# A change to a kernel

A Trainium2 kernel in raw Bass. Each change is traced through the code before it is run; then its result is given, and at the end why.

## The inputs

From the reference program:

~~~python
kernel_name = 'mk_conv_seq_d2_conv_nchw256_r2_a0c261'
~~~

The reference program's inputs, by name, type and shape:

~~~text
x: float32 [8, 128, 64, 64]
L0_conv_sa_wq: float32 [128, 128]
L0_conv_sa_wk: float32 [128, 128]
L0_conv_sa_wv: float32 [128, 128]
L0_conv_sa_wf: float32 [128, 128]
L0_conv_sa_bf: float32 [128]
L0_conv_ca_wq: float32 [128, 128]
L0_conv_ca_wk: float32 [128, 128]
L0_conv_ca_wv: float32 [128, 128]
L0_conv_ca_wf: float32 [128, 128]
L0_conv_ca_bf: float32 [128]
L0_conv_ln_self_g: float32 [128]
L0_conv_ln_self_b: float32 [128]
L0_conv_ln_cross_g: float32 [128]
L0_conv_ln_cross_b: float32 [128]
L0_conv_ffn_w1: float32 [128, 512]
L0_conv_ffn_b1: float32 [512]
L0_conv_ffn_w2: float32 [512, 128]
L0_conv_ffn_b2: float32 [128]
L0_conv_ln_out_g: float32 [128]
L0_conv_ln_out_b: float32 [128]
L1_conv_weight: float32 [128, 128, 3, 3]
L1_conv_gamma: float32 [128]
L1_conv_beta: float32 [128]
~~~

## The kernel

This version passes the check below. Parts that the changes do not touch are left out, as marked.

~~~python
from contextlib import ExitStack
from collections import namedtuple
import concourse.bass as bass
from concourse import mybir
ALU = mybir.AluOpType
ACT = mybir.ActivationFunctionType
AX = mybir.AxisListType
F32 = mybir.dt.float32
F16 = mybir.dt.float16
BF16 = mybir.dt.bfloat16
IMAGES, C, H, W = 8, 128, 64, 64
WIN = 8
TOK = WIN * WIN
HEADS = 8
DH = C // HEADS
STRIPS = H // WIN
SW = WIN * W
PAIRS = SW // (2 * TOK)
DOWN = 4
LH = H // DOWN
LT = LH * LH
LPAIRS = LT // (2 * TOK)
STRIDE = WIN // DOWN
KP = LH - STRIDE + WIN
DF = 512
FB = DF // C
VC = 66
MAP = W + 2
TAPS = 9
EPS = 1e-5
QS = DH ** -0.5
CHUNK = 1024
CHUNKS = H * W // CHUNK
PER = STRIPS // 2
Unit = namedtuple("Unit", "kind half par no pairs body crosses image i")
def attention_conv(nc, x, wq, wk, wv, wf, bias_rows, gains, shifts, b1, w1, w2, convw, bn, consts, out):
    with ExitStack() as ctx:
        def sb(name, shape, dt=F32):
            return ctx.enter_context(nc.sbuf_tensor(name, shape, dt))
        def bank(name):
            return ctx.enter_context(nc.psum_tensor(name, [128, 512], F32))
        def sem(name):
            return ctx.enter_context(nc.semaphore(name))
        self_out = nc.dram_tensor("self_out", (IMAGES * STRIPS, C, SW), F32, kind="Internal").ap()
        ffn_out = nc.dram_tensor("ffn_out", (IMAGES, C, H * W), F32, kind="Internal").ap()
        wq_sb, wk_sb, wv_sb, wf_sb = (sb(n, [128, 2, C]) for n in ("wq_sb", "wk_sb", "wv_sb", "wf_sb"))
        w1_sb = sb("w1_sb", [128, DF])
        w2_sb = sb("w2_sb", [128, FB, C])
        b1_sb = sb("b1_sb", [128, FB])
        gain = sb("gain", [128, 3])
        shift = sb("shift", [128, 3])
        bn_sb = sb("bn_sb", [128, 2])
        convs = sb("convs", [128, TAPS, C], BF16)
        ident = sb("ident", [128, 128])
        headmask = sb("headmask", [128, 4])
        identb = sb("identb", [128, 128], BF16)
        ones2_f = sb("ones2_f", [2, 128])
        ones2 = sb("ones2", [2, 128], F16)
        brow_f = sb("brow_f", [1, 3 * C])
        brow_hi = sb("brow_hi", [1, 3 * C], F16)
        brow_lo = sb("brow_lo", [1, 3 * C], F16)
        brow = sb("brow", [2, 3, C], F16)
        half_neg = sb("half_neg", [128, PAIRS])
        eps = sb("eps", [128, PAIRS])
        xself = sb("xself", [128, 2, SW])
        xcross = sb("xcross", [128, 2, SW])
        xpatch = sb("xpatch", [128, 2, SW])
        xlow = sb("xlow", [128, LT])
        qc_hi = sb("qc_hi", [128, 8 * TOK], F16)
        qc_lo = sb("qc_lo", [128, 8 * TOK], F16)
        qm_hi = sb("qm_hi", [128, 2, 8, 4, TOK], F16)
        qm_lo = sb("qm_lo", [128, 2, 8, 4, TOK], F16)
        ks_hi = sb("ks_hi", [128, 2, 8, 2, TOK], F16)
        ks_lo = sb("ks_lo", [128, 2, 8, 2, TOK], F16)
# ... lines 75 to 101 left out
        smap = sb("smap", [128, MAP, MAP], BF16)
        yconv = sb("yconv", [128, IMAGES * H * W], F16)
        ystats = sb("ystats", [128, IMAGES * STRIPS, 6])
        bnv = sb("bnv", [128, 8])
        lastx = sb("lastx", [128, CHUNKS, CHUNK])
        lasty = sb("lasty", [128, 2, CHUNK])
        ps_proj, ps_hid, ps_max, ps_s, ps_o, ps_t, ps_y, ps_y2 = (
            bank(n) for n in ("ps_proj", "ps_hid", "ps_max", "ps_s", "ps_o", "ps_t", "ps_y", "ps_y2"))
        s_setup = sem("s_setup")
        s_brow = sem("s_brow")
        s_xself_in = [sem("s_xself_in0"), sem("s_xself_in1")]
        s_xcross = [sem("s_xcross0"), sem("s_xcross1")]
        s_self_stored = [sem("s_self_stored0"), sem("s_self_stored1")]
        s_x2_stored = [sem("s_x2_stored0"), sem("s_x2_stored1")]
        s_last_in = [sem(f"s_last_in{q}") for q in range(CHUNKS)]
        s_last_out = [sem(f"s_last_out{q}") for q in range(CHUNKS)]
        s_prep_v = sem("s_prep_v")
        s_prep_a = sem("s_prep_a")
        s_prep_g = sem("s_prep_g")
# ... lines 121 to 175 left out
        s_sum = sem("s_sum")
        def pair_at(units, n):
            for u in units:
                if u is None or n < u.pairs:
                    return None if u is None else (u, n)
                n -= u.pairs
        def head(do, u):
            do("queries", u)
            do("masks_hi", u)
            do("gather", u)
            do("keys", u)
            do("keys_lo", u)
            do("masks_lo", u)
            do("values", u)
            do("take_values", u)
            do("rough", u, 0)
            do("scores", u, 0)
            do("rough", u, 1)
        ends_mixed = {
            "cross": ({0: dict(beside=("turn", "residual"), behind=("project",)),
# ... lines 196 to 202 left out
        ends_narrow = {
# ... lines 204 to 208 left out
            "self": ({0: dict(beside=("turn",), behind=("project",)), 1: dict(close=("apply",)),
                      2: dict(first=("spread",)), 3: dict(beside=("pool",))},
                     {})}
        starts_mixed = {0: (("queries",), ("masks_hi",)), 1: (("keys",), ("keys_lo", "masks_lo")),
                        2: ((), ("values", "take_values"))}
        starts_narrow = {0: ((), ("queries", "masks_hi")), 1: (("keys",), ("keys_lo", "masks_lo")),
                         2: ((), ("values", "take_values"))}
        def run_unit(do, u, older, before, after, narrow):
            starts = starts_narrow if narrow else starts_mixed
            tables = ends_narrow if narrow else ends_mixed
            def ends(k, place):
                for unit_of, distance in ((older, 1), (before, 0)):
                    if unit_of is None:
                        continue
                    for stage in tables[unit_of.kind][distance].get(k, {}).get(place, ()):
                        if stage not in ("conv", "conv_stats"):
                            do(stage, unit_of)
                        elif not narrow and not (type(unit_of.i) is int and unit_of.i + unit_of.half == 0):
                            do(stage, unit_of, unit_of.i * 2 + (unit_of.half - 1))
                        elif narrow and unit_of.half == 1:
                            do(stage, unit_of, unit_of.i)
            for k in range(u.pairs):
                nxt = pair_at((u, after), k + 1)
                over = pair_at((u, after), k + 2)
                before_it, behind_it = starts.get(k, ((), ())) if after else ((), ())
                if nxt:
                    do("scores", *nxt)
                if over:
                    do("rough", *over)
                ends(k, "first")
                if after and k == 0:
                    do("gather", after)
                for stage in before_it:
                    do(stage, after)
                ends(k, "beside")
                do("weigh", u, k)
                ends(k, "close")
                for stage in behind_it:
                    do(stage, after)
                ends(k, "behind")
                if narrow and k == u.pairs - 1:
                    do("residual", u)
        def unit(kind, half, par, no, body, crosses, image, i):
            return Unit(kind, half, par, no, LPAIRS if kind == "low" else PAIRS, body, crosses, image, i)
        def strips_of_image(do, fori, units_at):
            def body(i):
                units = units_at(i)
                earlier = units_at(i - 1)[-2:] if not (type(i) is int and i == 0) else [None, None]
                later = units_at(i + 1)[0] if not (type(i) is int and i == PER - 1) else None
                row = earlier + units + [later]
                for n in range(2, len(row) - 1):
                    run_unit(do, row[n], row[n - 2], row[n - 1], row[n + 1], len(units) == 2)
            head(do, units_at(0)[0])
            body(0)
            with fori(0, PER - 2) as i:
                body(i + 1)
            body(PER - 1)
            return units_at(PER - 1)[-2:]
        def finish(do, older, last, low):
            if last.kind == "self":
                for stage in ("turn", "project", "apply", "spread", "pool"):
                    do(stage, last)
                ends = []
            elif low is not None:
                do("spread", older)
                do("pool", older)
# ... lines 275 to 277 left out
            else:
# ... lines 279 to 293 left out
                for strip in range(2 * PER - 2, STRIPS):
                    do("conv", last, strip)
                    do("conv_stats", last, strip)
                return
            def end():
                if ends:
                    do(ends.pop(0), last)
            do("make_low", low)
            do("queries", low)
            do("masks_hi", low)
            end()
            end()
            do("keys", low)
            do("keys_lo", low)
            do("masks_lo", low)
# ... lines 309 to 312 left out
            do("rough", low, 0)
            end()
            do("scores", low, 0)
            do("rough", low, 1)
            end()
            do("scores", low, 1)
            end()
            do("weigh", low, 0)
            end()
            do("weigh", low, 1)
            do("turn", low)
            do("residual", low)
            if last.kind == "cross":
                do("apply2", last)
            do("project", low)
            if last.kind == "cross":
                do("out", last)
                do("apply", low)
                do("conv", last, STRIPS - 2)
                do("spread", low)
                do("conv_stats", last, STRIPS - 2)
                do("conv", last, STRIPS - 1)
                do("pad_low", low)
                do("conv_stats", last, STRIPS - 1)
            else:
                for stage in ("apply", "spread", "pad_low"):
                    do(stage, low)
        def walk(fori, do):
            per_image = 2 * STRIPS + 1
            older, last = strips_of_image(do, fori, lambda i: [
                unit("self", h, h, i * 2 + h, i, 0, 0, i) for h in range(2)])
            low = unit("low", 0, 0, STRIPS, 0, 0, 0, 0)
            finish(do, older, last, low)
            with fori(0, IMAGES - 1) as n:
                def pairs_of_units(i):
                    no = n * per_image + (i * 4 + (STRIPS + 1))
                    bc = n * PER + i
                    return [unit("self" if u % 2 == 0 else "cross", u // 2, u % 2, no + u,
                                 bc + PER if u % 2 == 0 else bc, bc * 2 + u // 2, n, i) for u in range(4)]
                older, last = strips_of_image(do, fori, pairs_of_units)
                finish(do, older, last, unit("low", 0, 0, n * per_image + (3 * STRIPS + 1), n + 1,
                                             n * STRIPS + STRIPS, n, 0))
            older, last = strips_of_image(do, fori, lambda i: [
                unit("cross", h, h, i * 2 + (h + STRIPS + 1 + (IMAGES - 1) * per_image), i + (IMAGES - 1) * PER,
                     (i + (IMAGES - 1) * PER) * 2 + h, IMAGES - 1, i) for h in range(2)])
            finish(do, older, last, None)
        def out_follows(u):
            if u.kind == "low":
                return type(u.image) is not int
            return u.kind == "cross" and type(u.image) is int
        def convolved(u):
            if type(u.image) is int:
                return u.image * STRIPS + (2 * PER - 2 if type(u.i) is int and u.i * 2 + u.half == STRIPS - 1 else u.i)
            if type(u.i) is int and u.i == 0:
                return u.image * STRIPS
            return u.image * STRIPS + (u.i * 2 + (u.half - 1))
        def telling(stages):
            return lambda stage, *what: stages[stage](*what) if stage in stages else None
        def loads_after(u):
            if u.kind == "low" or (type(u.no) is int and u.no < 2):
                return None
            narrow = type(u.image) is int
            if type(u.i) is int and u.i == 0:
                return u.no - (1 if narrow else 2)
            return u.no - (1 if narrow else 3)
        def step(u):
            return PAIRS // u.pairs
        def pair_no(u, k):
            return u.no * PAIRS + k * step(u)
        def query_source(u):
            return xlow[:, :] if u.kind == "low" else (xself if u.kind == "self" else xcross)[:, u.half, :]
        def key_source(u):
            return xpatch[:, u.half, :] if u.kind == "cross" else query_source(u)
        def which(u):
            return 1 if u.kind == "cross" else 0
        block = ctx.enter_context(nc.Block())
        setup_loads = []
        for m in range(2):
            setup_loads += [(wq_sb[:, m, :], wq[m]), (wk_sb[:, m, :], wk[m]), (wv_sb[:, m, :], wv[m])]
            setup_loads += [(wf_sb[64 * h2:64 * h2 + 64, m, :], wf[m][h2]) for h2 in range(2)]
        setup_loads += [
            (w1_sb[:, :], w1), (w2_sb[:, :, :], w2.rearrange("(b f) n -> f b n", b=FB)), (b1_sb[:, :], b1),
            (gain[:, :], gains), (shift[:, :], shifts), (bn_sb[:, :], bn), (ident[:, :], consts[:, 0:128]),
            (headmask[:, :], consts[:, 128:132]), (half_neg[:, :], consts[:, 132:136]),
            (eps[:, :], consts[:, 264:268]),
            (ones2_f[:, :], consts[0:2, 136:264]), (brow_f[:, :], bias_rows),
            (hid[:, 0:3, :].rearrange("p a b -> p (a b)")[:, 0:TAPS * C], convw)]
        @block.sync
        def _(sp):
            for to, src in setup_loads[0::2]:
                sp.dma_start(to, src).then_inc(s_setup, 16)
            sp.wait_ge(s_prep_v, 2)
            for part, src in ((0, brow_hi), (1, brow_lo)):
                sp.dma_start(brow[part:part + 1, :, :], src[:, :].rearrange("p (a c) -> p a c", a=3)
                             ).then_inc(s_brow, 16)
            def load_tokens(u):
                strip = bass.ds(u.body * 2 + u.half, 1)
                if loads_after(u) is not None:
                    sp.wait_ge(s_resid, loads_after(u))
                if u.kind == "self":
                    sp.dma_start(xself[:, u.half, :], x[strip, :, :].rearrange("a c t -> (a c) t")
                                 ).then_inc(s_xself_in[u.half], 16)
                if u.kind == "cross":
                    sp.wait_ge(s_self_stored[u.half], u.body * 16 + 16)
                    sp.dma_start(xcross[:, u.half, :], self_out[strip, :, :].rearrange("a c t -> (a c) t")
                                 ).then_inc(s_xcross[u.half], 16)
            walk(nc.sync.Fori, telling({"queries": load_tokens}))
            for h in range(2):
                sp.wait_ge(s_x2_stored[h], 16 * IMAGES * PER)
            def chunk(dram, image, q):
                return dram[bass.ds(image, 1), :, q * CHUNK:(q + 1) * CHUNK].rearrange("a c t -> (a c) t")
            def load(image, q):
                sp.wait_ge(s_last_out[q], image * 16)
                sp.dma_start(lastx[:, q, :], chunk(ffn_out, image, q)).then_inc(s_last_in[q], 16)
            def store(image, q):
                sp.wait_ge(s_sum, image * CHUNKS + q + 1)
                sp.dma_start(chunk(out, image, q), lastx[:, q, :]).then_inc(s_last_out[q], 16)
            for q in range(CHUNKS):
                load(0, q)
            with nc.sync.Fori(0, IMAGES - 1) as i:
                for q in range(CHUNKS + 1):
                    if q < CHUNKS:
                        store(i, q)
                    if q:
                        load(i + 1, q - 1)
            for q in range(CHUNKS):
                store(IMAGES - 1, q)
            for q in range(CHUNKS):
                sp.wait_ge(s_last_out[q], 16 * IMAGES)
        @block.tensor
        def _(pe):
            mm = nc.tensor.matmul
            def project(u, kind):
                w = (wq_sb if kind == "q" else wk_sb)[:, which(u), :]
                src = (query_source(u) if kind == "q" else key_source(u)).rearrange(
                    "c (p w t) -> c p w t", w=2, t=TOK)
                n = u.pairs * TOK
                for g in range(2):
                    for win in range(2):
                        last = mm(ps_proj[64 * win:64 * win + 64, g * n:(g + 1) * n], w[:, 64 * g:64 * g + 64],
                                  src[:, :, win, :], start=True, stop=True, skip_group_check=True)
                last.then_inc(s_q if kind == "q" else s_k, 1)
            def project_q(u):
                if u.kind == "self":
                    pe.wait_ge(s_xself_in[u.half], u.body * 16 + 16)
                elif u.kind == "cross":
                    pe.wait_ge(s_xcross[u.half], u.body * 16 + 16)
                else:
                    pe.wait_ge(s_xlow, u.body + 1)
                pe.wait_ge(s_proj_free, u.no * 3)
                project(u, "q")
            def project_k(u):
                if u.kind == "cross":
                    pe.wait_ge(s_xpatch, u.body * 2 + (u.half + 1))
                pe.wait_ge(s_proj_free, u.no * 3 + 1)
                project(u, "k")
            def project_v(u):
                pe.wait_ge(s_proj_free, u.no * 3 + 2)
                src = key_source(u)
                for p in range(u.pairs):
                    last = mm(ps_proj[:, C * p:C * p + C], src[:, C * p:C * p + C], wv_sb[:, which(u), :],
                              start=True, stop=True, skip_group_check=True)
                last.then_inc(s_v, 1)
            def rough_scores(u, k):
# ... lines 477 to 485 left out
                last.then_inc(s_max, step(u))
            def scores(u, k):
                ps = ps_s
                pe.wait_ge(s_exp, pair_no(u, k))
# ... lines 490 to 516 left out
            def turn_heads(u):
                pe.wait_ge(s_on, u.no * PAIRS + PAIRS)
                pe.wait_ge(s_xt_out, u.no)
                pe.wait_ge(s_sign, u.crosses - 1 if out_follows(u) else u.crosses)
                for p in range(u.pairs):
                    last = mm(ps_t[:, C * p:C * p + C], onorm[:, u.par, p, :], ident[:, :], is_transpose=True,
                              start=True, stop=True, skip_group_check=True)
                last.then_inc(s_ot, 1)
            def residual(ps, pairs, src, bias):
                for p in range(pairs):
                    mm(ps[:, C * p:C * p + C], src[:, C * p:C * p + C], ident[:, :], is_transpose=True,
                       start=(p == 0), stop=False, skip_group_check=True)
                for p in range(pairs):
                    last = mm(ps[:, C * p:C * p + C], ones2[:, :], brow[:, bias, :], start=False, stop=False,
                              skip_group_check=True)
                return last
            def attention_residual(u):
                pe.wait_ge(s_xn, pair_no(u, 0))
                residual(ps_y, u.pairs, query_source(u), which(u)).then_inc(s_resid, 1)
            def project_out(u):
                pe.wait_ge(s_oT, u.no + 1)
                for p in range(u.pairs):
                    last = mm(ps_y[:, C * p:C * p + C], oT[:, C * p:C * p + C], wf_sb[:, which(u), :],
                              start=False, stop=True, skip_group_check=True)
                last.then_inc(s_y, 1)
            def turn_tokens(src, pairs, normalised, count_at, done):
                for p in range(pairs):
                    pe.wait_ge(normalised, count_at(p))
                    last = mm(ps_t[:, C * p:C * p + C], src[:, C * p:C * p + C], ident[:, :], is_transpose=True,
                              start=True, stop=True, skip_group_check=True)
                last.then_inc(done, 1)
            def spread(u):
                pe.wait_ge(s_sign, u.crosses)
                turn_tokens(xn, u.pairs, s_xn, lambda p: pair_no(u, p) + step(u), s_xt)
            def hidden(u, b):
                if b == 0:
                    pe.wait_ge(s_xt_out, u.no + 1)
                    pe.wait_ge(s_yconv, convolved(u))
                pe.wait_ge(s_relu, u.crosses * FB + b)
                if b < FB:
                    mm(ps_hid[:, :], w1_sb[:, C * b:C * b + C], xf[:, :], start=True, stop=True,
                       skip_group_check=True).then_inc(s_hid, 1)
                if b == 0:
                    pe.wait_ge(s_xn2, u.crosses * PAIRS)
                    residual(ps_y2, PAIRS, xf, 2)
                else:
# ... lines 563 to 567 left out
            def turn_out(u):
                turn_tokens(xn2, PAIRS, s_xn2, lambda p: u.crosses * PAIRS + p + 1, s_xt2)
            def conv(u, strip):
                pe.wait_ge(s_sign, u.image * STRIPS + (strip + (1 if type(strip) is int and strip == STRIPS - 1 else 2)))
                pe.wait_ge(s_relu, u.crosses * FB + FB)
                pe.wait_ge(s_yconv, u.image * STRIPS + strip)
                for t in range(TAPS):
                    dy, dx = t // 3, t % 3
# ... lines 576 to 578 left out
                last.then_inc(s_conv, 1)
            pe.wait_ge(s_setup, 16 * len(setup_loads))
            pe.wait_ge(s_brow, 16 * 2)
            pe.wait_ge(s_prep_v, 3)
            pe.wait_ge(s_prep_a, 1)
            pe.wait_ge(s_prep_g, 2)
# ... lines 585 to 593 left out
        def _(act):
            activation = nc.scalar.activation
            def take_q(u):
                act.wait_ge(s_q, u.no + 1)
                a = 2 * u.pairs
                activation(qc_hi[:, 0:a * TOK], ps_proj[:, 0:a * TOK], ACT.Identity, scale=QS).then_inc(s_qhi, 1)
            def mask_q_hi(u):
                a = 2 * u.pairs
                act.wait_ge(s_qhi, u.no + 1)
                for h in range(4):
                    last = activation(qm_hi[:, u.par, 0:a, h, :],
                                      qc_hi[:, 0:a * TOK].rearrange("p (a t) -> p a t", a=a), ACT.Identity,
                                      scale=headmask[:, h:h + 1])
                last.then_inc(s_qm_hi, 1)
            def take_k(u):
                act.wait_ge(s_k, u.no + 1)
                a = 2 * u.pairs
                for win in range(2):
                    r = slice(64 * win, 64 * win + 64)
                    last = activation(ks_hi[r, u.par, 0:a, win, :],
                                      ps_proj[r, 0:a * TOK].rearrange("p (a t) -> p a t", a=a), ACT.Identity)
                last.then_inc(s_khi, 1)
            def take_v(u):
                act.wait_ge(s_v, u.no + 1)
                a = 4 * u.pairs
                for win in range(2):
                    r = slice(64 * win, 64 * win + 64)
                    last = activation(vb_hi[r, u.par, 0:a, 32 * win:32 * win + 32],
                                      ps_proj[r, 0:a * 32].rearrange("p (a t) -> p a t", a=a), ACT.Identity)
                last.then_inc(s_vhi, 1)
            def exponentials(u, k):
                act.wait_ge(s_s, pair_no(u, k) + step(u))
                activation(prob[:, k % 2, :], ps_s[:, :], ACT.Exp)
                activation(prob_hi[:, k % 2, :], ps_s[:, :], ACT.Exp).then_inc(s_exp, step(u))
# ... lines 628 to 637 left out
            def take_output(u):
                act.wait_ge(s_xt, u.no + 1)
                if u.kind == "self":
                    act.wait_ge(s_self_stored[u.half], u.body * 16)
                    act.wait_ge(s_colsum, u.body * 2 + u.half)
                    to = xa[:, u.half, :]
                elif u.kind == "cross":
                    to = xf[:, :]
                else:
                    act.wait_ge(s_kv0, u.body)
                    to = low_out[:, :]
                m = which(u)
                activation(to, ps_t[:, 0:u.pairs * C], ACT.Identity, bias=shift[:, m:m + 1],
                           scale=gain[:, m:m + 1]).then_inc(s_xt_out, 1)
            def store_self(u):
                act.wait_ge(s_xt_out, u.no + 1)
                act.dma_start(self_out[bass.ds(u.body * 2 + u.half, 1), :, :].rearrange("a c t -> (a c) t"),
                              xa[:, u.half, :]).then_inc(s_self_stored[u.half], 16)
            def take_hidden(u, b):
                act.wait_ge(s_hid, u.crosses * FB + b + 1)
                activation(hid[:, b, :], ps_hid[:, :], ACT.Relu, bias=b1_sb[:, b:b + 1]).then_inc(s_relu, 1)
            def take_out(u):
                act.wait_ge(s_xt2, u.crosses + 1)
                act.wait_ge(s_x2_stored[u.half], u.body * 16)
                src = ps_t[:, :].rearrange("p (v r w) -> p v r w", v=WIN, r=WIN)
                activation(x2[:, u.half, :].rearrange("p (r v w) -> p v r w", r=WIN, v=WIN), src, ACT.Identity,
                           bias=shift[:, 2:3], scale=gain[:, 2:3]).then_inc(s_x2, 1)
                act.wait_ge(s_conv, u.image * STRIPS)
                rows = smap[:, bass.ds(u.i * 2 * WIN + (u.half * WIN + 1), WIN), 1:1 + W]
                activation(rows.rearrange("p r (v w) -> p v r w", v=WIN), src, ACT.Sign,
                           bias=shift[:, 2:3], scale=gain[:, 2:3]).then_inc(s_sign, 1)
                act.wait_ge(s_x2, u.crosses + 1)
                act.dma_start(ffn_out[bass.ds(u.image, 1), :, bass.ds(u.i * 2 * SW + u.half * SW, SW)
                                      ].rearrange("a c t -> (a c) t"),
                              x2[:, u.half, :]).then_inc(s_x2_stored[u.half], 16)
            def take_conv(u, strip):
                act.wait_ge(s_conv, u.image * STRIPS + (strip + 1))
                activation(yconv[:, bass.ds(u.image * H * W + strip * SW, SW)], ps_hid[:, :], ACT.Identity
                           ).then_inc(s_yconv, 1)
            for to, src in setup_loads[1::2]:
                act.dma_start(to, src).then_inc(s_setup, 16)
            act.wait_ge(s_setup, 16 * len(setup_loads))
            activation(convs[:, :, :].rearrange("p a b -> p (a b)"),
                       hid[:, 0:3, :].rearrange("p a b -> p (a b)")[:, 0:TAPS * C], ACT.Sign).then_inc(s_prep_a, 1)
            act.wait_ge(s_prep_v, 3)
            act.wait_ge(s_prep_g, 2)
            act.wait_ge(s_prep_a, 1)
# ... lines 685 to 691 left out
            with nc.scalar.Fori(0, IMAGES) as i:
                for q in range(CHUNKS):
                    act.wait_ge(s_sum, i * CHUNKS + (q - 1) if q else i * CHUNKS)
                    activation(lasty[:, q % 2, :], yconv[:, bass.ds(i * H * W + q * CHUNK, CHUNK)], ACT.Identity,
                               bias=bnv[:, 6:7], scale=bnv[:, 4:5]).then_inc(s_affine, 1)
        @block.vector
        def _(dve):
            v = nc.vector
            def split_q(u):
                dve.wait_ge(s_qhi, u.no + 1)
                a = 2 * u.pairs
                v.scalar_tensor_tensor(out=qc_lo[:, 0:a * TOK], in0=ps_proj[:, 0:a * TOK], scalar=QS,
                                       in1=qc_hi[:, 0:a * TOK], op0=ALU.mult, op1=ALU.subtract
                                       ).then_inc(s_proj_free, 1)
            def mask_q_lo(u):
                a = 2 * u.pairs
                dve.wait_ge(s_proj_free, u.no * 3 + 1)
                for h in range(4):
                    last = v.tensor_scalar(qm_lo[:, u.par, 0:a, h, :],
                                           qc_lo[:, 0:a * TOK].rearrange("p (a t) -> p a t", a=a),
                                           headmask[:, h:h + 1], None, ALU.mult)
                last.then_inc(s_qm_lo, 1)
            def split_k(u):
                dve.wait_ge(s_khi, u.no + 1)
                a = 2 * u.pairs
                for win in range(2):
                    r = slice(64 * win, 64 * win + 64)
                    last = v.tensor_tensor(ks_lo[r, u.par, 0:a, win, :],
                                           ps_proj[r, 0:a * TOK].rearrange("p (a t) -> p a t", a=a),
                                           ks_hi[r, u.par, 0:a, win, :], ALU.subtract)
                last.then_inc(s_proj_free, 1)
# ... lines 723 to 731 left out
            def maxima(u, k):
                dve.wait_ge(s_max, pair_no(u, k) + step(u))
                v.tensor_reduce(negmax[:, k % 2, :], ps_max[:, :].rearrange("p (a t) -> p a t", t=TOK), AX.X,
                                ALU.max, negate=True).then_inc(s_neg, step(u))
            def normalise(u, k):
                dve.wait_ge(s_pv, pair_no(u, k) + step(u))
# ... lines 738 to 757 left out
            def norm_apply(ps, to, mean_var, factor, pairs, count, rstd_done, done, by):
                dve.wait_ge(rstd_done, count)
                for p in range(pairs):
                    v.tensor_scalar(to[:, C * p:C * p + C], ps[:, C * p:C * p + C], mean_var[:, p, 0:1],
                                    factor[:, p:p + 1], ALU.subtract, ALU.mult).then_inc(done, by)
            def stats_of(u):
                norm_stats(ps_y, stats, mv, u.pairs, s_y, u.no + 1, s_stats, s_mv)
            def apply_to(u):
                norm_apply(ps_y, xn, mv, rstd, u.pairs, u.no + 1, s_rstd, s_xn, step(u))
            def stats2_of(u):
                norm_stats(ps_y2, stats2, mv2, PAIRS, s_y2, u.crosses + 1, s_stats2, s_mv2)
            def apply2_to(u):
                norm_apply(ps_y2, xn2, mv2, rstd2, PAIRS, u.crosses + 1, s_rstd2, s_xn2, 1)
            def pool(u):
                strip = u.body * 2 + u.half
                dve.wait_ge(s_xt_out, u.no + 1)
# ... lines 774 to 780 left out
            def make_low(low):
                dve.wait_ge(s_pooled, low.body * STRIPS + STRIPS)
                q = LH // WIN
                for wi in range(q):
                    last = v.tensor_scalar(
                        xlow[:, :].rearrange("p (a b s t) -> p a b s t", a=q, b=q, s=4)[:, wi, :, :, :],
                        low_sum[:, 4 * wi:4 * wi + 4, :].rearrange("p s (b t) -> p b s t", b=q),
                        1.0 / (DOWN * DOWN), None, ALU.mult)
                last.then_inc(s_xlow, 1)
            def pad_low(low):
                dve.wait_ge(s_xt_out, low.no + 1)
                dve.wait_ge(s_xpatch, low.body * STRIPS)
                q = LH // WIN
                for wi in range(q):
# ... lines 795 to 801 left out
                last.then_inc(s_kv0, 1)
                dve.wait_ge(s_kv0, low.body + 1)
                v.tensor_copy(kvpad[:, 0:LH, LH:KP], kvpad[:, 0:LH, 0:KP - LH]).then_inc(s_kv1, 1)
                dve.wait_ge(s_kv1, low.body + 1)
                v.tensor_copy(kvpad[:, LH:KP, :], kvpad[:, 0:KP - LH, :]).then_inc(s_kv, 1)
            def conv_stats(u, strip):
                dve.wait_ge(s_yconv, u.image * STRIPS + (strip + 1))
                v.bn_stats(ystats[:, bass.ds(u.image * STRIPS + strip, 1), :].rearrange("p a b -> p (a b)"),
                           yconv[:, bass.ds(u.image * H * W + strip * SW, SW)]).then_inc(s_ystats, 1)
            dve.wait_ge(s_setup, 16 * len(setup_loads))
            v.tensor_copy(brow_hi[:, :], brow_f[:, :]).then_inc(s_prep_v, 1)
            dve.wait_ge(s_prep_v, 1)
            v.tensor_tensor(brow_lo[:, :], brow_f[:, :], brow_hi[:, :], ALU.subtract).then_inc(s_prep_v, 1)
            v.tensor_copy(ones2[:, :], ones2_f[:, :])
            v.tensor_copy(identb[:, :], ident[:, :])
            v.memset(ks_hi[:, :, :, :, :], 0.0)
            v.memset(ks_lo[:, :, :, :, :], 0.0).then_inc(s_prep_v, 1)
            dve.wait_ge(s_prep_v, 3)
            dve.wait_ge(s_prep_g, 2)
            walk(nc.vector.Fori, telling({
                "queries": split_q, "masks_lo": mask_q_lo, "keys_lo": split_k,
                "take_values": split_v, "rough": maxima, "weigh": normalise, "project": stats_of,
                "apply": apply_to, "hidden4": stats2_of, "apply2": apply2_to, "pool": pool, "make_low": make_low,
                "pad_low": pad_low, "conv_stats": conv_stats}))
            dve.wait_ge(s_ystats, IMAGES * STRIPS)
            v.bn_aggr(bnv[:, 0:2], ystats[:, :, :].rearrange("p a b -> p (a b)")).then_inc(s_bn, 1)
            dve.wait_ge(s_bnr, 2)
            v.tensor_tensor(bnv[:, 4:5], bnv[:, 3:4], bn_sb[:, 0:1], ALU.mult).then_inc(s_bnab, 1)
            dve.wait_ge(s_bnab, 1)
            v.tensor_tensor(bnv[:, 5:6], bnv[:, 0:1], bnv[:, 4:5], ALU.mult).then_inc(s_bnab, 1)
            dve.wait_ge(s_bnab, 2)
            v.tensor_tensor(bnv[:, 6:7], bn_sb[:, 1:2], bnv[:, 5:6], ALU.subtract).then_inc(s_bnab, 1)
            with nc.vector.Fori(0, IMAGES) as i:
                for q in range(CHUNKS):
# ... lines 836 to 839 left out
        def _(pool):
            g = nc.gpsimd
            def inv_sqrt(var, var_eps, to, pairs, count, mv_done, var_done, rstd_done):
                pool.wait_ge(mv_done, count)
                g.tensor_tensor(var_eps[:, 0:pairs], var[:, 0:pairs, 1], eps[:, 0:pairs], ALU.add
                                ).then_inc(var_done, 1)
                pool.wait_ge(var_done, count)
                g.tensor_tensor(to[:, 0:pairs], var_eps[:, 0:pairs], half_neg[:, 0:pairs], ALU.pow
                                ).then_inc(rstd_done, 1)
            def split_prob(u, k):
                pool.wait_ge(s_exp, pair_no(u, k) + step(u))
                g.tensor_tensor(prob_lo[:, k % 2, :], prob[:, k % 2, :], prob_hi[:, k % 2, :], ALU.subtract
                                ).then_inc(s_prob, step(u))
            def rstd_of(u):
                inv_sqrt(mv, vareps, rstd, u.pairs, u.no + 1, s_mv, s_var, s_rstd)
            def rstd2_of(u):
                inv_sqrt(mv2, vareps2, rstd2, PAIRS, u.crosses + 1, s_mv2, s_var2, s_rstd2)
            def gather(u):
                if u.kind != "cross":
                    return
                pool.wait_ge(s_kv, u.image + 1)
                pool.wait_ge(s_resid, loads_after(u))
                pool.sem_inc(s_gather, 1)
                rows = kvpad[:, bass.ds(u.i * 2 * STRIDE + u.half * STRIDE, WIN), :]
                for win in range(STRIPS):
                    last = g.tensor_copy(
                        xpatch[:, u.half, TOK * win:TOK * win + TOK].rearrange("p (r c) -> p r c", r=WIN),
                        rows[:, :, STRIDE * win:STRIDE * win + WIN])
                last.then_inc(s_xpatch, 1)
            pool.wait_ge(s_setup, 16 * len(setup_loads))
            g.memset(smap[:, :, :], 0.0)
            g.memset(vb_lo[:, :, :, :], 0.0)
            g.memset(vb_hi[:, :, :, :], 0.0).then_inc(s_prep_g, 1)
            pool.wait_ge(s_prep_g, 1)
            for win in range(2):
                last = g.memset(vb_hi[64 * win:64 * win + 64, :, :, 64 + win:65 + win], 1.0)
            last.then_inc(s_prep_g, 1)
            walk(nc.gpsimd.Fori, telling({"gather": gather, "scores": split_prob, "project": rstd_of, "hidden4": rstd2_of}))
            pool.wait_ge(s_bn, 1)
            g.tensor_tensor(bnv[:, 2:3], bnv[:, 1:2], eps[:, 0:1], ALU.add).then_inc(s_bnr, 1)
            pool.wait_ge(s_bnr, 1)
            g.tensor_tensor(bnv[:, 3:4], bnv[:, 2:3], half_neg[:, 0:1], ALU.pow).then_inc(s_bnr, 1)
def kernel(**inputs):
    import numpy as np
# ... lines 884 to 886 left out
    L0 = {k[len("L0_conv_"):]: t for k, t in a.items() if k.startswith("L0_conv_")}
    both = lambda name: np.stack([L0["sa_" + name], L0["ca_" + name]])
    consts = np.zeros((128, 268), np.float32)
# ... lines 890 to 894 left out
    consts[:, 136:264] = 1.0
    consts[:, 264:268] = EPS
    arrays = {
        "x": a["x"].reshape(IMAGES, C, STRIPS, WIN, W // WIN, WIN).transpose(0, 2, 1, 4, 3, 5
                                                                             ).reshape(IMAGES * STRIPS, C, SW),
        "wq": both("wq"), "wk": both("wk"), "wv": both("wv"),
        "wf": both("wf").reshape(2, HEADS // 2, 2, DH, C).transpose(0, 2, 1, 3, 4).reshape(2, 2, C // 2, C),
        "bias_rows": np.stack([L0["sa_bf"], L0["ca_bf"], L0["ffn_b2"]]).reshape(1, 3 * C),
        "gains": np.stack([L0["ln_self_g"], L0["ln_cross_g"], L0["ln_out_g"]], axis=1),
        "shifts": np.stack([L0["ln_self_b"], L0["ln_cross_b"], L0["ln_out_b"]], axis=1),
        "b1": L0["ffn_b1"].reshape(FB, C).T,
        "w1": L0["ffn_w1"], "w2": L0["ffn_w2"],
        "convw": a["L1_conv_weight"].transpose(1, 2, 3, 0).reshape(C, TAPS * C),
        "bn": np.stack([a["L1_conv_gamma"], a["L1_conv_beta"]], axis=1),
        "consts": consts,
    }
    nc = bacc.Bacc("TRN2", target_bir_lowering=False, num_devices=1)
    maps, args = {}, {}
    for name, t in arrays.items():
        t = np.ascontiguousarray(t)
        maps["in_" + name] = t
        args[name] = nc.dram_tensor("in_" + name, t.shape, F32, kind="ExternalInput").ap()
    out = nc.dram_tensor("out_0", (IMAGES, C, H * W), F32, kind="ExternalOutput").ap()
    attention_conv(nc, out=out, **args)
# ... lines 919 to 921 left out
~~~

## The check

Each version is built for the chip and then run in the instruction-level simulator with its race detector on. The run must end, and the outputs must be finite and agree with the reference within bounds. A version can fail by a data race, a semaphore race, a deadlock, NaN or inf, wrong values, a read of memory that it has not written, or a refusal by the build. The simulator fills memory that was never written with NaN and refuses most reads of bytes that still belong to an earlier tile.

## Change 1, to the kernel above

~~~diff
--- before.py
+++ after.py
@@ -32,8 +32,8 @@
 CHUNK = 1024
 CHUNKS = H * W // CHUNK
 PER = STRIPS // 2
-Unit = namedtuple("Unit", "kind half par no pairs body crosses image i")
-def attention_conv(nc, x, wq, wk, wv, wf, bias_rows, gains, shifts, b1, w1, w2, convw, bn, consts, out):
+Unit = namedtuple("Unit", "kind half par no pairs body crosses image i narrow")
+def attention_conv(nc, x, wq, wk, wv, wf, bias_rows, columns, w1, w2, convw, consts, out):
     with ExitStack() as ctx:
         def sb(name, shape, dt=F32):
             return ctx.enter_context(nc.sbuf_tensor(name, shape, dt))
@@ -46,22 +46,19 @@
         wq_sb, wk_sb, wv_sb, wf_sb = (sb(n, [128, 2, C]) for n in ("wq_sb", "wk_sb", "wv_sb", "wf_sb"))
         w1_sb = sb("w1_sb", [128, DF])
         w2_sb = sb("w2_sb", [128, FB, C])
-        b1_sb = sb("b1_sb", [128, FB])
-        gain = sb("gain", [128, 3])
-        shift = sb("shift", [128, 3])
-        bn_sb = sb("bn_sb", [128, 2])
+        columns_sb = sb("columns_sb", [128, 8 + FB])
+        gain, shift = columns_sb[:, 0:3], columns_sb[:, 3:6]
+        b1_sb, bn_sb = columns_sb[:, 6:6 + FB], columns_sb[:, 6 + FB:8 + FB]
+        consts_sb = sb("consts_sb", [128, 2 * 128 + 12])
+        ident, headmask, half_neg = consts_sb[:, 0:128], consts_sb[:, 128:132], consts_sb[:, 132:136]
+        ones2_f, eps = consts_sb[0:2, 136:264], consts_sb[:, 264:268]
         convs = sb("convs", [128, TAPS, C], BF16)
-        ident = sb("ident", [128, 128])
-        headmask = sb("headmask", [128, 4])
         identb = sb("identb", [128, 128], BF16)
-        ones2_f = sb("ones2_f", [2, 128])
         ones2 = sb("ones2", [2, 128], F16)
         brow_f = sb("brow_f", [1, 3 * C])
         brow_hi = sb("brow_hi", [1, 3 * C], F16)
         brow_lo = sb("brow_lo", [1, 3 * C], F16)
         brow = sb("brow", [2, 3, C], F16)
-        half_neg = sb("half_neg", [128, PAIRS])
-        eps = sb("eps", [128, PAIRS])
         xself = sb("xself", [128, 2, SW])
         xcross = sb("xcross", [128, 2, SW])
         xpatch = sb("xpatch", [128, 2, SW])
@@ -108,6 +105,7 @@
         ps_proj, ps_hid, ps_max, ps_s, ps_o, ps_t, ps_y, ps_y2 = (
             bank(n) for n in ("ps_proj", "ps_hid", "ps_max", "ps_s", "ps_o", "ps_t", "ps_y", "ps_y2"))
         s_setup = sem("s_setup")
+        s_bias = sem("s_bias")
         s_brow = sem("s_brow")
         s_xself_in = [sem("s_xself_in0"), sem("s_xself_in1")]
         s_xcross = [sem("s_xcross0"), sem("s_xcross1")]
@@ -181,9 +179,9 @@
                 n -= u.pairs
         def head(do, u):
             do("queries", u)
-            do("masks_hi", u)
             do("gather", u)
             do("keys", u)
+            do("masks_hi", u)
             do("keys_lo", u)
             do("masks_lo", u)
             do("values", u)
@@ -213,7 +211,8 @@
                         2: ((), ("values", "take_values"))}
         starts_narrow = {0: ((), ("queries", "masks_hi")), 1: (("keys",), ("keys_lo", "masks_lo")),
                          2: ((), ("values", "take_values"))}
-        def run_unit(do, u, older, before, after, narrow):
+        def run_unit(do, u, older, before, after):
+            narrow = u.narrow
             starts = starts_narrow if narrow else starts_mixed
             tables = ends_narrow if narrow else ends_mixed
             def ends(k, place):
@@ -248,8 +247,9 @@
                 ends(k, "behind")
                 if narrow and k == u.pairs - 1:
                     do("residual", u)
-        def unit(kind, half, par, no, body, crosses, image, i):
-            return Unit(kind, half, par, no, LPAIRS if kind == "low" else PAIRS, body, crosses, image, i)
+        def unit(kind, half, par, no, body, crosses, image, i, narrow):
+            return Unit(kind, half, par, no, LPAIRS if kind == "low" else PAIRS, body, crosses, image, i,
+                        narrow)
         def strips_of_image(do, fori, units_at):
             def body(i):
                 units = units_at(i)
@@ -257,14 +257,13 @@
                 later = units_at(i + 1)[0] if not (type(i) is int and i == PER - 1) else None
                 row = earlier + units + [later]
                 for n in range(2, len(row) - 1):
-                    run_unit(do, row[n], row[n - 2], row[n - 1], row[n + 1], len(units) == 2)
-            head(do, units_at(0)[0])
+                    run_unit(do, row[n], row[n - 2], row[n - 1], row[n + 1])
             body(0)
             with fori(0, PER - 2) as i:
                 body(i + 1)
             body(PER - 1)
             return units_at(PER - 1)[-2:]
-        def finish(do, older, last, low):
+        def finish(do, older, last, low, nxt):
             if last.kind == "self":
                 for stage in ("turn", "project", "apply", "spread", "pool"):
                     do(stage, last)
@@ -298,6 +297,9 @@
             def end():
                 if ends:
                     do(ends.pop(0), last)
+            def start(stage, *pair):
+                if nxt is not None:
+                    do(stage, nxt, *pair)
             do("make_low", low)
             do("queries", low)
             do("masks_hi", low)
@@ -316,52 +318,71 @@
             do("rough", low, 1)
             end()
             do("scores", low, 1)
+            start("queries")
             end()
             do("weigh", low, 0)
+            start("keys")
             end()
             do("weigh", low, 1)
             do("turn", low)
             do("residual", low)
+            start("masks_hi")
+            start("keys_lo")
             if last.kind == "cross":
                 do("apply2", last)
             do("project", low)
+            start("values")
             if last.kind == "cross":
                 do("out", last)
-                do("apply", low)
+            do("apply", low)
+            start("masks_lo")
+            if last.kind == "cross":
                 do("conv", last, STRIPS - 2)
-                do("spread", low)
+            start("take_values")
+            do("spread", low)
+            if last.kind == "cross":
                 do("conv_stats", last, STRIPS - 2)
                 do("conv", last, STRIPS - 1)
-                do("pad_low", low)
+            do("pad_low", low)
+            start("rough", 0)
+            start("scores", 0)
+            start("rough", 1)
+            if last.kind == "cross":
                 do("conv_stats", last, STRIPS - 1)
-            else:
-                for stage in ("apply", "spread", "pad_low"):
-                    do(stage, low)
         def walk(fori, do):
             per_image = 2 * STRIPS + 1
-            older, last = strips_of_image(do, fori, lambda i: [
-                unit("self", h, h, i * 2 + h, i, 0, 0, i) for h in range(2)])
-            low = unit("low", 0, 0, STRIPS, 0, 0, 0, 0)
-            finish(do, older, last, low)
-            with fori(0, IMAGES - 1) as n:
-                def pairs_of_units(i):
+            def mixed(n):
+                def units_at(i):
                     no = n * per_image + (i * 4 + (STRIPS + 1))
                     bc = n * PER + i
                     return [unit("self" if u % 2 == 0 else "cross", u // 2, u % 2, no + u,
-                                 bc + PER if u % 2 == 0 else bc, bc * 2 + u // 2, n, i) for u in range(4)]
-                older, last = strips_of_image(do, fori, pairs_of_units)
-                finish(do, older, last, unit("low", 0, 0, n * per_image + (3 * STRIPS + 1), n + 1,
-                                             n * STRIPS + STRIPS, n, 0))
-            older, last = strips_of_image(do, fori, lambda i: [
-                unit("cross", h, h, i * 2 + (h + STRIPS + 1 + (IMAGES - 1) * per_image), i + (IMAGES - 1) * PER,
-                     (i + (IMAGES - 1) * PER) * 2 + h, IMAGES - 1, i) for h in range(2)])
-            finish(do, older, last, None)
+                                 bc + PER if u % 2 == 0 else bc, bc * 2 + u // 2, n, i, False) for u in range(4)]
+                return units_at
+            def image(n, nxt):
+                older, last = strips_of_image(do, fori, mixed(n))
+                finish(do, older, last, unit("low", 0, 1, n * per_image + (3 * STRIPS + 1), n + 1,
+                                             n * STRIPS + STRIPS, n, 0, False), nxt)
+            def alone(i):
+                return [unit("self", h, h, i * 2 + h, i, 0, 0, i, True) for h in range(2)]
+            def last_alone(i):
+                return [unit("cross", h, h, i * 2 + (h + STRIPS + 1 + (IMAGES - 1) * per_image),
+                             i + (IMAGES - 1) * PER, (i + (IMAGES - 1) * PER) * 2 + h, IMAGES - 1, i, True)
+                        for h in range(2)]
+            head(do, alone(0)[0])
+            older, last = strips_of_image(do, fori, alone)
+            finish(do, older, last, unit("low", 0, 1, STRIPS, 0, 0, 0, 0, True), mixed(0)(0)[0])
+            with fori(0, IMAGES - 2) as n:
+                image(n, mixed(n + 1)(0)[0])
+            image(IMAGES - 2, None)
+            head(do, last_alone(0)[0])
+            older, last = strips_of_image(do, fori, last_alone)
+            finish(do, older, last, None, None)
         def out_follows(u):
             if u.kind == "low":
-                return type(u.image) is not int
-            return u.kind == "cross" and type(u.image) is int
+                return not u.narrow
+            return u.kind == "cross" and u.narrow
         def convolved(u):
-            if type(u.image) is int:
+            if u.narrow:
                 return u.image * STRIPS + (2 * PER - 2 if type(u.i) is int and u.i * 2 + u.half == STRIPS - 1 else u.i)
             if type(u.i) is int and u.i == 0:
                 return u.image * STRIPS
@@ -371,10 +392,9 @@
         def loads_after(u):
             if u.kind == "low" or (type(u.no) is int and u.no < 2):
                 return None
-            narrow = type(u.image) is int
             if type(u.i) is int and u.i == 0:
-                return u.no - (1 if narrow else 2)
-            return u.no - (1 if narrow else 3)
+                return u.no - (1 if u.narrow else 2)
+            return u.no - (1 if u.narrow else 3)
         def step(u):
             return PAIRS // u.pairs
         def pair_no(u, k):
@@ -386,19 +406,16 @@
         def which(u):
             return 1 if u.kind == "cross" else 0
         block = ctx.enter_context(nc.Block())
-        setup_loads = []
-        for m in range(2):
-            setup_loads += [(wq_sb[:, m, :], wq[m]), (wk_sb[:, m, :], wk[m]), (wv_sb[:, m, :], wv[m])]
-            setup_loads += [(wf_sb[64 * h2:64 * h2 + 64, m, :], wf[m][h2]) for h2 in range(2)]
-        setup_loads += [
-            (w1_sb[:, :], w1), (w2_sb[:, :, :], w2.rearrange("(b f) n -> f b n", b=FB)), (b1_sb[:, :], b1),
-            (gain[:, :], gains), (shift[:, :], shifts), (bn_sb[:, :], bn), (ident[:, :], consts[:, 0:128]),
-            (headmask[:, :], consts[:, 128:132]), (half_neg[:, :], consts[:, 132:136]),
-            (eps[:, :], consts[:, 264:268]),
-            (ones2_f[:, :], consts[0:2, 136:264]), (brow_f[:, :], bias_rows),
+        setup_loads = [
+            (consts_sb[:, :], consts), (columns_sb[:, :], columns),
+            (wq_sb[:, :, :], wq.rearrange("m c n -> c m n")), (wk_sb[:, :, :], wk.rearrange("m c n -> c m n")),
+            (wv_sb[:, :, :], wv.rearrange("m c n -> c m n")),
             (hid[:, 0:3, :].rearrange("p a b -> p (a b)")[:, 0:TAPS * C], convw)]
+        setup_loads += [(wf_sb[64 * h2:64 * h2 + 64, :, :], wf[h2].rearrange("m r n -> r m n")) for h2 in range(2)]
+        setup_loads += [(w1_sb[:, :], w1), (w2_sb[:, :, :], w2.rearrange("(b f) n -> f b n", b=FB))]
         @block.sync
         def _(sp):
+            sp.dma_start(brow_f[:, :], bias_rows).then_inc(s_bias, 16)
             for to, src in setup_loads[0::2]:
                 sp.dma_start(to, src).then_inc(s_setup, 16)
             sp.wait_ge(s_prep_v, 2)
@@ -808,14 +825,15 @@
                 dve.wait_ge(s_yconv, u.image * STRIPS + (strip + 1))
                 v.bn_stats(ystats[:, bass.ds(u.image * STRIPS + strip, 1), :].rearrange("p a b -> p (a b)"),
                            yconv[:, bass.ds(u.image * H * W + strip * SW, SW)]).then_inc(s_ystats, 1)
-            dve.wait_ge(s_setup, 16 * len(setup_loads))
+            v.memset(ks_hi[:, :, :, :, :], 0.0)
+            v.memset(ks_lo[:, :, :, :, :], 0.0)
+            dve.wait_ge(s_bias, 16)
             v.tensor_copy(brow_hi[:, :], brow_f[:, :]).then_inc(s_prep_v, 1)
             dve.wait_ge(s_prep_v, 1)
             v.tensor_tensor(brow_lo[:, :], brow_f[:, :], brow_hi[:, :], ALU.subtract).then_inc(s_prep_v, 1)
+            dve.wait_ge(s_setup, 16 * len(setup_loads))
             v.tensor_copy(ones2[:, :], ones2_f[:, :])
-            v.tensor_copy(identb[:, :], ident[:, :])
-            v.memset(ks_hi[:, :, :, :, :], 0.0)
-            v.memset(ks_lo[:, :, :, :, :], 0.0).then_inc(s_prep_v, 1)
+            v.tensor_copy(identb[:, :], ident[:, :]).then_inc(s_prep_v, 1)
             dve.wait_ge(s_prep_v, 3)
             dve.wait_ge(s_prep_g, 2)
             walk(nc.vector.Fori, telling({
@@ -866,7 +884,6 @@
                         xpatch[:, u.half, TOK * win:TOK * win + TOK].rearrange("p (r c) -> p r c", r=WIN),
                         rows[:, :, STRIDE * win:STRIDE * win + WIN])
                 last.then_inc(s_xpatch, 1)
-            pool.wait_ge(s_setup, 16 * len(setup_loads))
             g.memset(smap[:, :, :], 0.0)
             g.memset(vb_lo[:, :, :, :], 0.0)
             g.memset(vb_hi[:, :, :, :], 0.0).then_inc(s_prep_g, 1)
@@ -874,6 +891,7 @@
             for win in range(2):
                 last = g.memset(vb_hi[64 * win:64 * win + 64, :, :, 64 + win:65 + win], 1.0)
             last.then_inc(s_prep_g, 1)
+            pool.wait_ge(s_setup, 16 * len(setup_loads))
             walk(nc.gpsimd.Fori, telling({"gather": gather, "scores": split_prob, "project": rstd_of, "hidden4": rstd2_of}))
             pool.wait_ge(s_bn, 1)
             g.tensor_tensor(bnv[:, 2:3], bnv[:, 1:2], eps[:, 0:1], ALU.add).then_inc(s_bnr, 1)
@@ -898,14 +916,15 @@
         "x": a["x"].reshape(IMAGES, C, STRIPS, WIN, W // WIN, WIN).transpose(0, 2, 1, 4, 3, 5
                                                                              ).reshape(IMAGES * STRIPS, C, SW),
         "wq": both("wq"), "wk": both("wk"), "wv": both("wv"),
-        "wf": both("wf").reshape(2, HEADS // 2, 2, DH, C).transpose(0, 2, 1, 3, 4).reshape(2, 2, C // 2, C),
+        "wf": both("wf").reshape(2, HEADS // 2, 2, DH, C).transpose(2, 0, 1, 3, 4).reshape(2, 2, C // 2, C),
         "bias_rows": np.stack([L0["sa_bf"], L0["ca_bf"], L0["ffn_b2"]]).reshape(1, 3 * C),
-        "gains": np.stack([L0["ln_self_g"], L0["ln_cross_g"], L0["ln_out_g"]], axis=1),
-        "shifts": np.stack([L0["ln_self_b"], L0["ln_cross_b"], L0["ln_out_b"]], axis=1),
-        "b1": L0["ffn_b1"].reshape(FB, C).T,
+        "columns": np.concatenate([
+            np.stack([L0["ln_self_g"], L0["ln_cross_g"], L0["ln_out_g"]], axis=1),
+            np.stack([L0["ln_self_b"], L0["ln_cross_b"], L0["ln_out_b"]], axis=1),
+            L0["ffn_b1"].reshape(FB, C).T,
+            np.stack([a["L1_conv_gamma"], a["L1_conv_beta"]], axis=1)], axis=1),
         "w1": L0["ffn_w1"], "w2": L0["ffn_w2"],
         "convw": a["L1_conv_weight"].transpose(1, 2, 3, 0).reshape(C, TAPS * C),
-        "bn": np.stack([a["L1_conv_gamma"], a["L1_conv_beta"]], axis=1),
         "consts": consts,
     }
     nc = bacc.Bacc("TRN2", target_bir_lowering=False, num_devices=1)
~~~

### Trace

1. The diff, hunk by hunk.
- `Unit` gains `narrow`; the arguments `gains`, `shifts`, `b1`, `bn` become `columns`.
- The small constants become views of `columns_sb` [128,12] and `consts_sb` [128,268].
- New semaphore `s_bias`.
- `head`: `masks_hi` moves after `keys`.
- `run_unit` takes `narrow` from the unit, and `unit` gets it as an argument.
- `head` leaves `strips_of_image`; `finish` gains `nxt`.
- `finish`: stages of the next self unit are interleaved with the low unit's tail. This touches `ps_proj`, `ps_max`, `ps_s`, `qc_hi`, `qc_lo`, `qm_*`, `ks_*`, `vb_*`, `negmax`, `prob`, `prob_hi`, `prob_lo` and `xself`.
- `walk`: the loop runs `IMAGES - 2` trips, image 6 is peeled, and low units get `par` 1.
- `out_follows`, `convolved`, `loads_after` test `u.narrow`.
- `setup_loads` shrinks to 10 entries; `brow_f` is loaded on `s_bias`.
- Vector setup: the memsets come first, and the waits are reordered.
- GpSimd: the `s_setup` wait moves below the memsets.
- Host: `wf` is transposed differently and `columns` is built.

2. Layouts. `columns` is gains 3, shifts 3, b1 4, bn 2, which is 12 columns, matching `0:3`, `3:6`, `6:10`, `10:12`. The `consts_sb` slices equal the old `consts` slices, and 2·128+12 = 268. `wf` was (m, h2, 64, C) and `transpose(2, 0, 1, 3, 4)` makes it (h2, m, 64, C). `wf[h2].rearrange("m r n -> r m n")` gives [64,2,128], so `wf_sb[64*h2+r, m]` holds the same row as before. All views keep the partition in dim 0 and stay fp32 in SBUF. Every waiter uses `16 * len(setup_loads)` = 160, the full total.

3. Vector setup. `brow_f` is read after `dve.wait_ge(s_bias, 16)`, one DMA on its own semaphore. `ones2_f` and `ident` are read after the `s_setup` wait. Are the `ks_hi`/`ks_lo` memsets still ordered before `take_k` on ScalarE? They lost their own increment. The Trainium skill, "PSUM — Partial Sum Buffer", states that the VectorE queue is strict FIFO and that an attached increment fires on completion. The memsets precede all three `s_prep_v` increments by at least one instruction, and ScalarE waits `s_prep_v >= 3`. For `split_k`, `dve.wait_ge(s_prep_v, 3)` stands in between. The passing version covered `ks_hi`, `ones2` and `identb` only by a later instruction's increment as well, which is the same form.

4. GpSimd setup. The memsets write `smap`, `vb_lo`, `vb_hi`, none of which is a target in `setup_loads`. `eps` and `half_neg` are first read in the walk, behind the moved wait.

5. Unit numbering. Alone: 0 to 7; low: 8; `mixed(0)`: 9 to 24; low 25; `mixed(1)` starts at 17+9 = 26; `mixed(6)` starts at 111, low 127; `last_alone` starts at 9+119 = 128. The numbers equal the old ones. `narrow` is True exactly where `image` was a Python int before. Image 6 now has an int image with `narrow` False, which is why the tests changed. Lines left out of `finish` and others might still test the type; they are not printed.

6. `head` reorder, unit 0 and unit 128. ScalarE runs `take_q`, `take_k`, `mask_q_hi`. `take_k` waits `s_k >= no+1`; `project_k` waits `s_proj_free >= 3no+1`, which comes from `split_q` after `s_qhi`. No link needs `mask_q_hi`. The stage table lines are left out, but `starts_narrow` places `keys` before `keys_lo` too, so the cycle check is clean.

7. Does the next unit's `queries` find `ps_proj` free? For unit 9, `project_q` waits `s_proj_free >= 27`, reached after low 8's `split_v`. Keys wait 28, values 29; for unit 26 the values are 78, 79, 80. Each increment comes from the VectorE reader, which itself waited on ScalarE's read (`s_qhi`, `s_khi`). The bank is never shared.

8. `xself[:, 0]` load for unit 9: `loads_after` gives 9−2 = 7, so `s_resid >= 7`, meaning unit 6's residual is done. Unit 6 is the last user of half 0. For unit 26 the wait is 24; the last half-0 self unit is 21. SP skips low units, so its sequence has not moved. `s_xself_in[0]` for unit 9: body 4, wait 80, the fifth load.

9. `qc_hi` overwrite by `take_q(9)`. Its readers were `mask_q_hi(8)` on the same engine and `split_q(8)` on VectorE. The chain is `split_q(8)` → `s_proj_free` → `project_q(9)` → `s_q >= 10`. For `mask_q_hi(8)`: `project_q(9)` is issued after low's `rough` and `scores` stages, whose mask waits are in lines left out. `qc_lo` is written by `split_q(9)` after `s_qhi`, behind `project_q(9)`, which follows low's `scores` and their wait for `mask_q_lo(8)`, in lines left out.

10. Parity. Unit 9 has `par` 0, so low had to leave slot 0, and it now takes slot 1. The unit before low is 7 (`par` 1) or cross 24 (`par` 1). Does low's `mask_q_hi` overwrite `qm_hi[:, 1]` while `last` reads it? `project_q(low)` is issued on TensorE after all of `last`'s scores and weighs. The tensor engine page of the Trainium skill, "TensorE: Matmul & The Clock Gate", states that matmuls start and end in program order. So `s_q >= low.no+1` covers them, and `s_k`, `s_v` cover `ks_hi` and `vb_hi` likewise. The VectorE lo writes follow `s_qhi` and `s_khi`.

11. `onorm[:, 1]` is now shared by `last` and low. For `last` self, `turn` precedes everything of low. For `last` cross, `turn` also comes before everything of low, in lines left out, and the stages in `ends` are popped by `end()`; six printed calls occur before `do("weigh", low, 0)`. The list and `normalise` are left out. If `turn(last)` is issued before weigh of low, `dve.wait_ge(s_pv, ...)` orders the write after it on TensorE. `turn` must precede `project`, `apply`, `spread` and the hidden stages, and the last `end()` comes before `apply2`.

12. Slot 0 for unit 9 or 26. `take_k` writes `ks_hi[:, 0]` after `s_k`; the last slot-0 reader is unit 6 or 23, long finished. `take_v` writes `vb_hi[:, 0]` after `s_v`, issued after low's weighs, which now read slot 1.

13. Deadlock in the tail. TensorE: project low, values next, `turn_out`, conv 6, spread low, conv 7, rough, scores, rough. ScalarE: `mask_q_hi`, `take_out`, `take_conv`, `take_v`, `take_output`, `take_conv`, `exponentials`. VectorE: `split_k`, `apply2_to`, `stats_of`, apply, `mask_q_lo`, `split_v`, `conv_stats`, `pad_low`, `maxima` twice, `conv_stats`. `project_v` needs `split_k`, issued earlier. `take_v` needs `project_v`, earlier. `spread` needs `s_sign` from `take_out` and `s_xn` from apply, both earlier. All engines follow one common order and each printed wait points backward in it.

14. `scores(nxt, 0)` waits `s_exp >= pair_no` = 36 for unit 9; low's second exponential raises it to 32+2+2 = 36. `prob[:, 0]` reuse follows the order of the old `head`, since rough, scores, rough still come after `pad_low`.

15. Missing `gather`. Every `nxt` is a self unit, for which `gather` returns at once. The cross unit 10 gathers in `run_unit` after `s_kv >= 1`, which `pad_low` raised earlier. Unit 128 still gets `head`, with `loads_after` 127.

16. Weighing. No printed line leaves an access unordered or a count unreachable. The riskiest new access is low writing parity slot 1 directly behind a `par` 1 unit, closed by `act.wait_ge(s_q, u.no + 1)` and TensorE order; next come the early memsets, closed by `wait_ge(s_prep_v, 3)`. The remaining doubt lies in unprinted lines and in the larger code from peeling image 6. The forecast is a pass.

Verdict before the run: it passes the check (chance of passing: 77 in 100).

### Result

The version passed the check.

## Why change 1 passed

A near version failed with a data race:

~~~text
RaceCondition: Serialization hazard (Pool instruction with Q7 core 4 writing SBUF partitions 64-79 then Pool instruction with Q7 core 0 writing SBUF partitions 64-79): the earlier instruction is Pool instruction #7 and engine Pool is only synchronized with Pool instructions through #6 when the current instruction issues; two Q7 cores both reading, or both writing, the same 16 SBUF partitions at the same time can corrupt data and hang the Pool engine (seen on trn2 hardware). Make the Pool engine wait for the earlier instruction's completion before it issues the current one.
Earlier instruction:
I-15995 :  PL Memset out=[dt.bfloat16@smap_set:[[4356, 128], [1, 4356]]] mode=Const constant=0 
[cut]
~~~

From that version to this one:

~~~diff
--- before.py
+++ after.py
@@ -885,7 +885,7 @@
                         rows[:, :, STRIDE * win:STRIDE * win + WIN])
                 last.then_inc(s_xpatch, 1)
+            g.memset(smap[:, :, :], 0.0)
             g.memset(vb_lo[:, :, :, :], 0.0)
             g.memset(vb_hi[:, :, :, :], 0.0).then_inc(s_prep_g, 1)
-            g.memset(smap[:, :, :], 0.0)
             pool.wait_ge(s_prep_g, 1)
             for win in range(2):
~~~

The exposed place is the GpSimd setup, where the change moves the `s_setup` wait and leaves the memsets at the head of the stream. The rule comes from the message: two Q7 cores writing the same 16 SBUF partitions at the same time is a hazard, unless Pool waits for the earlier instruction's completion. Cores are counted from the operand's start partition.

The three full memsets start at partition 0, so partitions 64-79 go to core 4 in each. The memset of `vb_hi[64 * win:64 * win + 64, ...]` with `win` = 1 starts at partition 64, so core 0 writes partitions 64-79. It meets core 4 of any full memset still in flight, even one on another tensor.

In the passing order `smap` comes first and `g.memset(vb_hi[:, :, :, :], 0.0).then_inc(s_prep_g, 1)` comes last. `pool.wait_ge(s_prep_g, 1)` therefore covers all three, as it did in the kernel before the change.

The near version puts the `smap` memset after that increment. The wait then reaches only #6, and `smap` is #7 (I-15995), exactly as the message says. The later instruction is cut from the message; it is likely the `win` = 1 memset. The pass is a simulator result; the chip was not run.

The trace in hindsight. The pass was forecast without testing the hazard that the near version exposes. Step 4 checked the Pool memsets only against `setup_loads`. It never asked whether `pool.wait_ge(s_prep_g, 1)` covers every full memset before the one starting at partition 64. Step 16 ranked the parity slot as the riskiest place.

Step 6 reaches a true result, but by an argument that does not carry it, in "`starts_narrow` places `keys` before `keys_lo` too, so the cycle check is clean": `starts_narrow` issues `masks_hi` before `keys`, so it does not support the new order. Step 11 miscounts in "six printed calls occur before `do("weigh", low, 0)`": five printed `end()` calls come before it, and the sixth stands between the two `weigh` calls of low.

Steps 5, 9, 11 and 14 rested partly on left-out lines of `finish`, `scores` and `normalise`. The run settles those doubts and the code size of peeled image 6, for the simulator only.

To carry over. When GpSimd setup instructions are moved, check that the increment awaited before an instruction with a nonzero start partition covers the last earlier Pool write to those partitions, whichever tensor that write targets.
